# A change to a kernel

A Trainium2 kernel in raw Bass. Each change is traced through the code before it is run; then its result is given, and at the end why.

## The inputs

From the reference program:

~~~python
kernel_name = 'mk_adaln_ffn_d2_seqx_r4_87d449'
~~~

The reference program's inputs, by name, type and shape:

~~~text
x: float32 [64, 64, 1024]
cond_128: float32 [64, 128]
fside_S_0: float32 [64]
L0_cond_weight: float32 [64, 16, 9]
L0_cond_c_weight: float32 [64, 128]
L0_ffn_weight: float32 [1024, 1024]
L1_cond_W0: float32 [128, 128]
L1_cond_b0: float32 [128]
L1_cond_W1: float32 [128, 128]
L1_cond_b1: float32 [128]
L1_cond_W2: float32 [128, 8]
L1_cond_b2: float32 [8]
L1_cond_weight: float32 [8, 64, 64, 1]
L1_cond_bias_k: float32 [8, 64]
L1_ffn_W: float32 [1024, 1024]
L1_ffn_b: float32 [1024]
L1_ffn_A: float32 [1024, 32]
L1_ffn_Bmat: float32 [32, 1024]
L1_ffn_LiMEs: float32 [8, 32]
~~~

## The kernel

This version passes the check below. Parts that the changes do not touch are left out, as marked.

~~~python
from contextlib import ExitStack
import numpy as np
import concourse.bass as bass
from concourse import mybir
F32 = mybir.dt.float32
F16 = mybir.dt.float16
BF16 = mybir.dt.bfloat16
U32 = mybir.dt.uint32
I32 = mybir.dt.int32
ALU = mybir.AluOpType
ACT = mybir.ActivationFunctionType
AX = mybir.AxisListType
RMAX = bass.bass_isa.ReduceOp.absmax
P = 128
B, CH, L = 64, 64, 1024
GRP, CG = 4, 16
TAPS = 9
PH = 8
MB = L // PH
NT = B // 2
NL = L // P
HALF = L // 2
NK, HID = 8, 128
R, E = 32, 8
NTOK = B * CH
NANCH = NTOK // 2
NJ = NANCH // P
ZW = 64 + R + E
QMAX = 127.0
MAGIC = 12582912.0
EXPMASK = 0x7F800000
TOP = 13
def program(nc, x, cond, fside, w_conv, w_ctx, w_q, mlp_w0, mlp_b0, mlp_w1, mlp_b1, mlp_w2, mlp_b2,
            mix_w, mix_b, w_ffn, b_ffn, w_a, w_b, limes, out):
    ctx = ExitStack()
    with ctx:
        ctx.enter_context(nc.allow_non_contiguous_dma(reason="small weights"))
        def sb(name, shape, dt):
            return ctx.enter_context(nc.sbuf_tensor(name, shape, dt))
        sems = {}
        def sem(name):
            if name not in sems:
                sems[name] = ctx.enter_context(nc.semaphore(name))
            return sems[name]
# ... lines 45 to 54 left out
        kw = mixT[0:NK, :, :].rearrange("k a t -> k (a t)")
        agg = mixb_all[0:B, :, :].rearrange("b a t -> b (a t)").rearrange("b (i o) -> b i o", i=CH)
# ... lines 57 to 69 left out
        ident = sb("ident", [P, P], F32)
# ... lines 71 to 74 left out
        ybias = sb("ybias", [P, B, GRP], F32)
        fside_b = sb("fside_b", [P, GRP], F32)
# ... lines 77 to 85 left out
        mb2_b = sb("mb2_b", [B, NK], F32)
        mixb_k = sb("mixb_k", [NK, CH], F32)
        agg_b = sb("agg_b", [B, CH], F32)
# ... lines 89 to 91 left out
        att = sb("att", [B, NK], F32)
        att_e = sb("att_e", [B, NK], F32)
        att_s = sb("att_s", [B, 4], F32)
        attT = sb("attT", [NK, B], F32)
# ... lines 96 to 104 left out
        w_max = sb("w_max", [P, 6], F32)
        w_exp = sb("w_exp", [P, 6], F32)
# ... lines 107 to 123 left out
        limes_nat = sb("limes_nat", [E, R], F32)
        limesT = sb("limesT", [R, E], F32)
# ... lines 126 to 143 left out
        ps = ctx.enter_context(nc.psum_tensor("ps", [P, 8 * 512], F32))
        def bank(n, k=1):
            return ps[:, n * 512:(n + k) * 512]
        ps_ph, ps_conv, ps_acc, ps_mix, ps_tr, ps_small = bank(0), bank(1, 2), bank(3, 2), bank(5), bank(6), bank(7)
        ps_trb = ps_tr.bitcast(BF16)
        agg_dram = nc.dram_tensor("agg_scratch", [B, CH, CH], F32, kind="Internal").ap()
        aggb_dram = nc.dram_tensor("aggb_scratch", [B * CH], F32, kind="Internal").ap()
        x2_dram = nc.dram_tensor("x2_scratch", [NT, P, 2 * L], F16, kind="Internal").ap()
        xb_dram = nc.dram_tensor("xb_scratch", [NT, P, L], F32, kind="Internal").ap()
        def w_halves(i, c):
            t = 4 * i + c if isinstance(i, int) else NT
            return range(8 * t, 8 * t + 8) if t in (0, 1) else ()
        def wq_buf(o):
            return yv[:, :, :].rearrange("p a b -> p (a b)") if o % 2 == 0 else u[:, :]
# ... lines 158 to 160 left out
        def at(i, c, k=1, d=0):
            return i * (4 * k) + (k * c + d)
        def wait(eng, name, val):
            if not isinstance(val, int) or val > 0:
                eng.wait_ge(sem(name), val)
        def bodies(eng, body):
            first = 5
            n = (NT - 1 - first) // 4
            for t in range(-1, first):
                body(0, t, lambda o, t=t: 0 <= t + o < NT)
            with eng.Fori(0, n) as i:
                for c in range(first, first + 4):
                    body(i, c, lambda o: True)
            for t in range(first + 4 * n, NT + 4):
                body(n, t - 4 * n, lambda o, t=t: 0 <= t + o < NT)
# ... lines 176 to 181 left out
                sp.dma_start(fside_b[:, g:g + 1], fside[g * CG:(g + 1) * CG].rearrange("(a c) -> a c", a=1).to_broadcast([PH, CG])).then_inc(sem("fside_loaded"), 16)
# ... lines 183 to 185 left out
            sp.dma_start(limes_nat[:, :], limes).then_inc(sem("limes_loaded"), 16)
            sp.dma_start(b_rank, w_b).then_inc(sem("limes_loaded"), 16)
# ... lines 188 to 195 left out
            sp.wait_ge(sem("conv_wT_ready"), 2)
# ... lines 197 to 200 left out
            sp.wait_ge(sem("agg_ready"), 8)
            sp.dma_start(agg_dram, agg).then_inc(sem("agg_saved"), 16)
            sp.wait_ge(sem("agg_b_ready"), 1)
# ... lines 204 to 211 left out
            def step(i, c, load=True, xb_out=True, x2_out=True):
                if load:
                    wait(sp, "x1_ready", at(i, c, 2, -6))
                    sp.dma_start(x_in[:, c % 4, :], x_t[at(i, c)]).then_inc(sem(f"x_loaded{c % 4}"), 16)
                if x2_out:
                    wait(sp, "lo_ready", at(i, c, 2, -8))
                    sp.dma_start(x2_dram[at(i, c, 1, -5)],
                                 x2_cols[:, (c + 1) % 2].rearrange("p h c t -> p (h c t)")).then_inc(sem(f"x2_saved{(c + 1) % 2}"), 16)
                if xb_out:
                    wait(sp, "xb_ready", at(i, c, 1, -3))
                    sp.dma_start(xb_dram[at(i, c, 1, -4)], xb[:, c % 2, :]).then_inc(sem(f"xb_saved{c % 2}"), 16)
# ... lines 223 to 232 left out
            def fetch(i, c):
                wait(sp, "h_ready", at(i, c, 1, -3))
                sp.dma_start(x2_in[:, c % 4].rearrange("p h c t -> p (h c t)"), x2_dram[at(i, c)]).then_inc(sem(f"x2_loaded{c % 4}"), 16)
                wait(sp, "out_ready", at(i, c, 2, -6))
                sp.dma_start(xb_in[:, c % 4, :], xb_dram[at(i, c)]).then_inc(sem(f"xb_loaded{c % 4}"), 16)
# ... lines 238 to 243 left out
        def _(pe):
# ... lines 245 to 251 left out
            tr(ps_small[:, 0:B], cond_nat[:, :], ident[0:B, 0:B])
            tr(ps_small[:, B:B + CH], w_ctx_nat[:, :], ident[0:CH, 0:CH]).then_inc(sem("condT_psum"), 1)
            pe.wait_ge(sem("condT_ready"), 3)
            for g in range(GRP):
                last = mm(ps_small[:, 128 + g * B:128 + (g + 1) * B], w_ctx_rep[:, g].rearrange("p a c -> p (a c)"),
                          condT[:, :], start=True, stop=True)
            last.then_inc(sem("ctx_psum"), 1)
            pe.wait_ge(sem("mlp_loaded"), 16 * 6)
            mm(ps_mix[:, 0:B], mw0[:, :], condT[:, :], start=True, stop=True).then_inc(sem("mlp_psum"), 1)
            pe.wait_ge(sem("h_act"), 1)
            mm(ps_mix[:, 64:64 + B], mw1[:, :], h0[:, :], start=True, stop=True).then_inc(sem("mlp_psum"), 1)
            pe.wait_ge(sem("h_act"), 2)
            mm(ps_mix[0:B, 128:128 + NK], h1[:, :], mw2[:, :], start=True, stop=True).then_inc(sem("mlp_psum"), 1)
            pe.wait_ge(sem("att_ready"), 1)
            tr(ps_mix[0:NK, 192:192 + B], att[:, :], ident[0:B, 0:B]).then_inc(sem("mlp_psum"), 1)
            pe.wait_ge(sem("attT_ready"), 1)
            pe.wait_ge(sem("kw_loaded"), 32)
            pe.wait_ge(sem("conv_wT_ready"), 2)
            for n in range(8):
                if n >= 4:
                    pe.wait_ge(sem("agg_ready"), n - 3)
                mm(bank(1 + n % 4)[0:B, :], attT[:, :], kw[:, n * 512:(n + 1) * 512], start=True, stop=True).then_inc(sem("agg_psum"), 1)
            pe.wait_ge(sem("ybias_ready"), 1)
            mm(ps_small[0:B, 0:CH], attT[:, :], mixb_k[:, :], start=True, stop=True).then_inc(sem("agg_b_psum"), 1)
            for o in range(NL):
                pe.wait_ge(sem("wq_ready"), o + 1)
                if o >= 2:
                    pe.wait_ge(sem("wqT_ready"), o - 1)
                bk = (ps_tr if o % 2 == 0 else ps_ph).bitcast(BF16)
                q = yq if o % 2 == 0 else yqT
                qv = q[:, :, :].rearrange("p a b -> p (a b)").rearrange("p (m e) -> p e m", e=PH)
                for p in range(PH):
                    last = tr(bk[:, p * P:(p + 1) * P], qv[:, p, :], identb[:, :])
                last.then_inc(sem("wqT_psum"), 1)
            pe.wait_ge(sem("agg_ready"), 8)
            for o in range(NL):
                last = mm(ps_acc[:, o * P:(o + 1) * P], wq_scale[:, o:o + 1].to_broadcast([P, P]), ident[:, :], start=True, stop=True)
            last.then_inc(sem("wsc_psum"), 1)
            pe.wait_ge(sem("limes_loaded"), 32)
            pe.wait_ge(sem("agg_b_ready"), 1)
            tr(ps_small[0:R, 0:E], limes_nat[:, :], ident[0:E, 0:E]).then_inc(sem("limesT_psum"), 1)
            pe.wait_ge(sem("limesT_ready"), 1)
            pe.wait_ge(sem("wqT_ready"), NL)
            def dense_weights(i, c):
                for n in w_halves(i, c):
                    if n == 0:
                        pe.wait_ge(sem("wsc_ready"), 1)
                        for a in range(4):
                            pe.wait_ge(sem(f"w_loaded{a}"), 16)
                    if n >= 2:
                        pe.wait_ge(sem("w_lo_ready"), n - 1)
                    for o in range(4):
                        last = tr(ps_acc[:, (n % 2) * HALF + o * P:(n % 2) * HALF + (o + 1) * P],
                                  w_nat[:, 4 * (n % 2) + o, (n // 2) * P:(n // 2 + 1) * P], ident[:, :])
                    last.then_inc(sem("wT_psum"), 1)
            def phases(i, c, s):
                if s == 0:
                    wait(pe, "blk_ready", at(i, c, 1, 1))
                    wait(pe, "ph_ready", at(i, c, 4, 0))
                else:
                    wait(pe, "ph_ready", at(i, c, 4, 2))
                bk = ps_ph.rearrange("p (q m) -> p q m", q=4)
                for m in range(4):
                    last = tr(bk[:, :, m * 32:(m + 1) * 32], x_blk[:, m, s].rearrange("p e c -> p (e c)"), ident[:, :])
                last.then_inc(sem("ph_psum"), 1)
            def conv(i, c):
                wait(pe, "ph_ready", at(i, c, 4, 4))
                wait(pe, "yb_ready", at(i, c))
                for g in range(GRP):
                    o = ps_conv[:, g * 2 * MB:(g + 1) * 2 * MB]
                    w = conv_w[:, g].rearrange("p v c -> p (v c)")
                    xg = x_ph[:, g % 2, g // 2:GRP:2, :]
                    mm(o, w[:, P:2 * P], xg[:, :, 0:MB], start=True, stop=False)
                    last = mm(o, w[:, 0:P], xg[:, :, 1:MB + 1], start=False, stop=True)
                last.then_inc(sem("conv_ready"), 1)
            def max_rows(i, c):
                wait(pe, "rowmax_ready", at(i, c, 1, 1))
                wait(pe, "z_ready", at(i, c, 1, -3))
                tr(ps_small[0:8, 0:P], rowmax[:, :], ident[:, :]).then_inc(sem("rowmaxT_ready"), 1)
            def max_back(i, c):
                wait(pe, "chanmax_ready", at(i, c, 1, 1))
                mm(ps_small[:, 128:136], chanmax_rep[:, :, :].rearrange("p a c -> p (a c)"), ident[0:8, 0:8], start=True, stop=True)
                mm(ps_small[:, 144:144 + CG], set_rows[:, :], chanmax[:, :], start=True, stop=True).then_inc(sem("max_psum"), 1)
            def tokens_out(i, c):
                wait(pe, "yq_ready", at(i, c, 1, 1))
                for s in range(8):
                    last = tr(ps_trb[:, s * P:(s + 1) * P], yq[:, s, :], identb[:, :])
                last.then_inc(sem("yqT_psum"), 1)
            def int_product(i, c, h):
                wait(pe, "yqT_ready", at(i, c, 1, 1))
                if isinstance(i, int) and at(i, c) == 0 and h == 0:
                    pe.wait_ge(sem("w_lo_ready"), 2 * NL)
                wait(pe, "f_ready", at(i, c, 2, h - 1))
                for p in range(PH):
                    last = mm(ps_acc[:, h * HALF:(h + 1) * HALF], yqT[:, p, :], wqT[:, p, h * HALF:(h + 1) * HALF],
                              start=p == 0, stop=p == PH - 1)
                last.then_inc(sem("acc_ready"), 1)
            def mix(i, c, h):
                if isinstance(i, int) and at(i, c) == 0 and h == 0:
                    pe.wait_ge(sem("mixT_loaded"), 32)
                wait(pe, "x1_ready", at(i, c, 2, 1 + h))
                wait(pe, "u_ready", at(i, c, 2, h))
                for k in range(4):
                    ck = 4 * h + k
                    last = mm(ps_mix[:, k * P:(k + 1) * P], x1[:, c % 2, ck * P:(ck + 1) * P], mixT[:, at(i, c), :],
                              start=True, stop=True)
                last.then_inc(sem("mix_ready"), 1)
# ... lines 359 to 371 left out
            def body(i, c, on):
# ... lines 373 to 388 left out
                if on(-2):
                    int_product(i, c - 2, 1)
                if on(1):
                    phases(i, c + 1, 1)
                if on(-1):
                    tokens_out(i, c - 1)
                dense_weights(i, c)
            pe.wait_ge(sem("conv_w_ready"), 16 * PH)
            pe.wait_ge(sem("x_ph_zeroed"), 2)
            bodies(pe, body)
            ps_h, ps_g = bank(0, 4), bank(4, 4)
            pe.wait_ge(sem("z_ready"), NT)
            anchors = zT.rearrange("p (j a e) -> p j a e", a=P, e=2)
# ... lines 402 to 405 left out
            def dense(i, c):
                wait(pe, f"x2_loaded{c % 4}", i * 16 + 16 * (c // 4 + 1))
                for h in range(2):
                    wait(pe, "out_ready", at(i, c, 2, h - 3))
                    o = ps_h[:, (c % 2) * L + h * HALF:(c % 2) * L + (h + 1) * HALF]
                    for k in range(NL):
                        for n, (a, w) in enumerate(((0, 0), (0, 1), (1, 0))):
                            mm(o, x2_in[:, c % 4, a, k, :], ffn_wT[:, w, k, h * HALF:(h + 1) * HALF],
                               start=k == 0 and n == 0, stop=k == NL - 1 and n == 2)
            def delta(i, c):
                wait(pe, "z_parts_ready", at(i, c, 1, 1))
                wait(pe, "out_ready", at(i, c, 2, -2))
                for h in range(2):
                    last = mm(bank(4 + 2 * (c % 2) + h), z_parts[:, c % 2, :], b_parts[:, h * HALF:(h + 1) * HALF], start=True, stop=True)
                last.then_inc(sem("h_ready"), 1)
# ... lines 421 to 441 left out
        def _(act):
            A = nc.scalar.activation
            for dst, src in ((mw0[:, :], mlp_w0), (mw1[:, :], mlp_w1), (mw2[:, :], mlp_w2),
# ... lines 445 to 447 left out
                act.dma_start(dst, src).then_inc(sem("mlp_loaded"), 16)
            act.dma_start(kw, mix_w.rearrange("k o i a -> k (o i a)")).then_inc(sem("kw_loaded"), 16)
            act.dma_start(mixb_k[:, :], mix_b).then_inc(sem("kw_loaded"), 16)
            act.wait_ge(sem("conv_wT_psum"), 1)
            A(conv_wT[:, :, 0:8, :].rearrange("p g k o -> p k g o"), ps_conv[0:CG, 0:512].rearrange("p (k g o) -> p k g o", k=8, g=GRP), ACT.Copy).then_inc(sem("conv_wT_ready"), 1)
            A(conv_wT[:, :, 8, :], ps_conv[0:CG, 512:576].rearrange("p (g o) -> p g o", g=GRP), ACT.Copy).then_inc(sem("conv_wT_ready"), 1)
            act.wait_ge(sem("condT_psum"), 1)
            A(condT[:, :], ps_small[:, 0:B], ACT.Copy).then_inc(sem("condT_ready"), 1)
            A(w_ctxT[:, :], ps_small[:, B:B + CH], ACT.Copy).then_inc(sem("w_ctxT_ready"), 1)
            act.wait_ge(sem("w_ctxT_ready"), 1)
            for g in range(GRP):
                last = A(w_ctx_rep[:, g], w_ctxT[:, g * CG:(g + 1) * CG].unsqueeze(1).to_broadcast([P, PH, CG]), ACT.Copy)
            last.then_inc(sem("condT_ready"), 2)
            act.wait_ge(sem("mlp_psum"), 1)
            A(h0[:, :], ps_mix[:, 0:B], ACT.Gelu, bias=mb01[:, 0:1]).then_inc(sem("h_act"), 1)
            act.wait_ge(sem("mlp_psum"), 2)
            A(h1[:, :], ps_mix[:, 64:64 + B], ACT.Gelu, bias=mb01[:, 1:2]).then_inc(sem("h_act"), 1)
            act.wait_ge(sem("att_logits_ready"), 2)
            A(att_e[:, :], att[:, :], ACT.Exp, bias=att_s[:, 0:1]).then_inc(sem("att_exp_ready"), 1)
            act.wait_ge(sem("mlp_psum"), 4)
            A(attT[:, :], ps_mix[0:NK, 192:192 + B], ACT.Copy).then_inc(sem("attT_ready"), 1)
            for n in range(8):
                act.wait_ge(sem("agg_psum"), n + 1)
                A(agg[:, :, 8 * n:8 * n + 8].rearrange("b i o -> b o i"),
                  bank(1 + n % 4)[0:B, :].rearrange("b (o i) -> b o i", o=8), ACT.Copy).then_inc(sem("agg_ready"), 1)
            for o in range(NL + 1):
                if o < NL:
                    act.wait_ge(sem("wq_inv_ready"), o + 1)
                    if o >= 2:
                        act.wait_ge(sem("wq_ready"), o - 1)
                    A(wq_buf(o), wq_nat[:, o * L:(o + 1) * L], ACT.Copy, scale=wq_inv[:, o:o + 1]).then_inc(sem("wq_scaled"), 1)
                if o >= 1:
                    act.wait_ge(sem("wqT_psum"), o)
                    bk = (ps_tr if (o - 1) % 2 == 0 else ps_ph).bitcast(BF16)
                    A(wqT[:, :, (o - 1) * P:o * P], bk.rearrange("p (e c) -> p e c", e=PH), ACT.Copy).then_inc(sem("wqT_ready"), 1)
            act.wait_ge(sem("wsc_psum"), 1)
            A(wsc_b[:, :], ps_acc, ACT.Copy).then_inc(sem("wsc_ready"), 1)
            act.wait_ge(sem("limesT_psum"), 1)
            A(limesT[:, :], ps_small[0:R, 0:E], ACT.Copy).then_inc(sem("limesT_ready"), 1)
            def dense_weights(i, c):
                for n in w_halves(i, c):
                    if n == 0:
                        act.wait_ge(sem("w_scale_ready"), 2)
                    act.wait_ge(sem("wT_psum"), n + 1)
                    h = slice((n % 2) * HALF, (n % 2 + 1) * HALF)
                    A(ffn_wT[:, 0, n // 2, h], ps_acc[:, h], ACT.Copy, scale=w_up[:, 0:1]).then_inc(sem("w_hi_ready"), 1)
            def phase_rows(i, c, s):
                wait(act, "ph_psum", at(i, c, 2, s + 1))
                bk = ps_ph.rearrange("p (q m) -> p q m", q=4)
                A(x_ph[0:64, s, :, 0:MB], bk[0:64], ACT.Copy).then_inc(sem("ph_ready"), 1)
                A(x_ph[64:128, s, :, 1:MB + 1], bk[64:128], ACT.Copy).then_inc(sem("ph_ready"), 1)
            def scale_rows(i, c):
                wait(act, "yinv_ready", at(i, c, 1, 1))
                wait(act, "yq_ready", at(i, c))
                for s in range(8):
                    last = A(yv[:, s, :], yb[:, c % 2, s, :], ACT.Copy, scale=yinv[:, s:s + 1])
                last.then_inc(sem("yv_ready"), 1)
            def tokens_sb(i, c):
                wait(act, "yqT_psum", at(i, c, 1, 1))
                A(yqT[:, :, :].rearrange("m p (s c) -> m s p c", s=8),
                  ps_trb.rearrange("m (s p c) -> m s p c", s=8, p=PH), ACT.Copy).then_inc(sem("yqT_ready"), 1)
            def high(i, c, h):
                wait(act, "u_ready", at(i, c, 2, 1 + h))
                if h == 0:
                    wait(act, "t_ready", at(i, c, 1, 1))
                    if not isinstance(i, int) or 4 * i + c >= 2:
                        wait(act, f"x2_saved{c % 2}", i * 32 + 16 * (c // 2))
                    wait(act, "z_psum", at(i, c, 1, -1))
                A(x2_cols[:, c % 2, 0, 4 * h:4 * h + 4, :].rearrange("p c t -> p (c t)"), u[:, h * HALF:(h + 1) * HALF],
                  ACT.Copy, scale=t_pair[:, c % 4, 0:1]).then_inc(sem("hi_ready"), 1)
            def rank_low(i, c):
                wait(act, "z_psum", at(i, c, 1, 1))
                wait(act, "z_ready", at(i, c))
                A(z_lo[:, :], ps_small[64:ZW, 256:384], ACT.Copy, scale=t_pair[64:ZW, c % 4, 1:2]).then_inc(sem("z_lo_ready"), 1)
            def row_sums(i, c):
                wait(act, "x1_ready", at(i, c, 2, 2))
                wait(act, "x1max_all_ready", at(i, c))
                A(abs_junk[:, :], x1[:, c % 2, :], ACT.Abs, accum_out=x1max[:, :]).then_inc(sem("x1max_ready"), 1)
            def body(i, c, on):
# ... lines 527 to 535 left out
                    high(i, c - 3, 1)
                if on(-4):
                    rank_low(i, c - 4)
                if on(1):
                    phase_rows(i, c + 1, 0)
                    phase_rows(i, c + 1, 1)
                dense_weights(i, c)
            act.wait_ge(sem("x_ph_zeroed"), 2)
            bodies(act, body)
            act.wait_ge(sem("gate_in_ready"), 1)
            A(gate[:, 3], gate[:, 2], ACT.Exp).then_inc(sem("gate_exp_ready"), 1)
            act.wait_ge(sem("gate_in_ready"), 2)
            A(gate[:, 5], gate[:, 5], ACT.Exp, scale=-2.0).then_inc(sem("gate_exp_ready"), 1)
            act.wait_ge(sem("gateT_psum"), 1)
            for s in range(2):
                act.wait_ge(sem(f"x2_saved{s}"), 16 * (NT // 2))
            A(gateT[:, :], bank(4, 4)[0:E, :], ACT.Copy).then_inc(sem("gateT_ready"), 1)
            def store(i, c):
                wait(act, "out_ready", at(i, c, 2, 2))
                act.dma_start(out_t[at(i, c)], o_sb[:, c % 2, :]).then_inc(sem(f"out_saved{c % 2}"), 16)
# ... lines 556 to 561 left out
        def _(pool):
            g = nc.gpsimd
            g.memset(ident[:, :], 0.0).then_inc(sem("ident_zero"), 1)
            g.memset(identb[:, :], 0.0).then_inc(sem("ident_zero"), 1)
            g.memset(set_rows[:, :], 1.0).then_inc(sem("ident_zero"), 1)
            pool.wait_ge(sem("ident_zero"), 3)
            for m in (ident, identb):
                g.affine_select(out=m[:, :], in_=m[:, :], compare_op=ALU.not_equal, fill=1.0, base=0,
                                pattern=[[-1, P]], channel_multiplier=1).then_inc(sem("ident_ready"), 1)
            g.affine_select(out=set_rows[:, :], in_=set_rows[:, :], compare_op=ALU.is_ge, fill=0.0, base=0,
                            pattern=[[1, P]], channel_multiplier=-CG).then_inc(sem("set_rows_half"), 1)
            pool.wait_ge(sem("set_rows_half"), 1)
            g.affine_select(out=set_rows[:, :], in_=set_rows[:, :], compare_op=ALU.is_ge, fill=0.0, base=CG - 1,
                            pattern=[[-1, P]], channel_multiplier=CG).then_inc(sem("ident_ready"), 1)
            g.memset(conv_w[:, :, :, :], 0.0).then_inc(sem("conv_w_zeroed"), 1)
            pool.wait_ge(sem("conv_w_zeroed"), 1)
            g.memset(x_ph[0:64, :, :, MB:MB + 1], 0.0).then_inc(sem("x_ph_zeroed"), 1)
            pool.wait_ge(sem("x_ph_zeroed"), 1)
            g.memset(x_ph[64:128, :, :, 0:1], 0.0).then_inc(sem("x_ph_zeroed"), 1)
            pool.wait_ge(sem("x_ph_zeroed"), 2)
            pool.wait_ge(sem("agg_psum"), 8)
            for e in range(2):
                g.memset(mixT[e * CH:(e + 1) * CH, :, (1 - e) * CH:(2 - e) * CH], 0.0).then_inc(sem("mixT_zeroed"), 1)
                pool.wait_ge(sem("mixT_zeroed"), e + 1)
            pool.wait_ge(sem("w_max_ready"), 6)
            g.partition_all_reduce(w_exp[:, :], w_max[:, :], P, RMAX).then_inc(sem("w_max_all"), 1)
            def tile_max(i, c):
                wait(pool, "x1max_ready", at(i, c, 1, 1))
                wait(pool, "t_ready", at(i, c))
                g.tensor_tensor(pool_turn[:, 1:2], pool_turn[:, 0:1], pool_turn[:, 0:1], ALU.add)
                g.partition_all_reduce(x1max_all[:, :], x1max[:, :], P, RMAX).then_inc(sem("x1max_all_ready"), 1)
            def with_bias(i, c):
                wait(pool, "x1_ready", at(i, c, 2, 2))
                if isinstance(i, int) and at(i, c) == 0:
                    pool.wait_ge(sem("w_lo_ready"), 2 * NL)
                if not isinstance(i, int) or 4 * i + c >= 2:
                    wait(pool, f"xb_saved{c % 2}", i * 32 + 16 * (c // 2))
                g.tensor_tensor(xb[:, c % 2, :], x1[:, c % 2, :], bias_b[:, :], ALU.add).then_inc(sem("xb_ready"), 1)
            def add_layer0(i, c, h):
                wait(pool, "f_ready", at(i, c, 2, h + 1))
                if isinstance(i, int) and at(i, c) == 1 and h == 0:
                    pool.wait_ge(sem("b_parts_ready"), 2)
                if h == 0:
                    wait(pool, "mix_ready", at(i, c, 2, -2))
                    wait(pool, "x1max_ready", at(i, c, 1, -1))
                s = slice(h * HALF, (h + 1) * HALF)
                g.tensor_tensor(x1[:, c % 2, s], x_in[:, c % 4, s], f16[:, s], ALU.add).then_inc(sem("x1_ready"), 1)
            def body(i, c, on):
                if on(-3):
                    tile_max(i, c - 3)
                    with_bias(i, c - 3)
                if on(-2):
                    add_layer0(i, c - 2, 0)
                    add_layer0(i, c - 2, 1)
            g.memset(pool_turn[:, :], 0.0).then_inc(sem("pool_turn_ready"), 1)
            pool.wait_ge(sem("pool_turn_ready"), 1)
            pool.wait_ge(sem("bias_loaded"), 16)
            bodies(pool, body)
            pool.wait_ge(sem("gmax_ready"), 2)
            g.partition_all_reduce(gmx[:, 2:4], gmx[:, 0:2], P, RMAX).then_inc(sem("gmax_all"), 1)
            pool.wait_ge(sem("z_max_ready"), 4)
            g.partition_all_reduce(z_exp[:, :], z_max[:, :], P, RMAX).then_inc(sem("z_max_all_ready"), 1)
        @block.vector
        def _(dve):
            v = nc.vector
            chain = [0]
            def link(ins):
                chain[0] += 1
                ins.then_inc(sem("vector_chain"), 1)
                dve.wait_ge(sem("vector_chain"), chain[0])
            dve.wait_ge(sem("ident_ready"), 3)
            v.tensor_reduce(chan_mask[:, :], ident[:, :].rearrange("p (s c) -> p c s", c=CG), AX.X, ALU.add).then_inc(sem("masks_ready"), 1)
            dve.wait_ge(sem("ctx_psum"), 1)
            dve.wait_ge(sem("fside_loaded"), 16 * GRP)
            v.tensor_tensor(ybias[:, :, :].rearrange("p b g -> p g b"), ps_small[:, 128:128 + GRP * B].rearrange("p (g b) -> p g b", g=GRP),
                            fside_b[:, :].unsqueeze(2).to_broadcast([P, GRP, B]), ALU.add).then_inc(sem("ybias_ready"), 1)
            dve.wait_ge(sem("mlp_psum"), 3)
            v.tensor_tensor(att[:, :], ps_mix[0:B, 128:128 + NK], mb2_b[:, :], ALU.add).then_inc(sem("att_logits_ready"), 1)
            dve.wait_ge(sem("att_logits_ready"), 1)
            v.tensor_reduce(att_s[:, 0:1], att[:, :], AX.X, ALU.max, negate=True).then_inc(sem("att_logits_ready"), 1)
            dve.wait_ge(sem("att_exp_ready"), 1)
            link(v.tensor_reduce(att_s[:, 1:2], att_e[:, :], AX.X, ALU.add))
            link(v.reciprocal(att_s[:, 2:3], att_s[:, 1:2]))
            v.tensor_scalar(att[:, :], att_e[:, :], att_s[:, 2:3], None, ALU.mult).then_inc(sem("att_ready"), 1)
            for o in range(NL + 1):
                if o < NL:
                    dve.wait_ge(sem(f"wq_loaded{o}"), 16)
                    link(v.tensor_reduce(wq_max[:, o:o + 1], wq_nat[:, o * L:(o + 1) * L], AX.X, ALU.max, apply_absolute_value=True))
                    link(v.tensor_scalar(wq_scale[:, o:o + 1], wq_max[:, o:o + 1], 1.0 / QMAX, 1e-30, ALU.mult, ALU.max))
                    v.reciprocal(wq_inv[:, o:o + 1], wq_scale[:, o:o + 1]).then_inc(sem("wq_inv_ready"), 1)
                if o >= 1:
                    dve.wait_ge(sem("wq_scaled"), o)
                    if o >= 3:
                        dve.wait_ge(sem("wqT_psum"), o - 2)
                    q = yq if o % 2 == 1 else yqT
                    v.tensor_scalar(q[:, :, :].rearrange("p a b -> p (a b)"), wq_buf(o - 1), MAGIC, -MAGIC, ALU.add, ALU.add).then_inc(sem("wq_ready"), 1)
            dve.wait_ge(sem("agg_b_psum"), 1)
            v.tensor_copy(agg_b[:, :], ps_small[0:B, 0:CH]).then_inc(sem("agg_b_ready"), 1)
            def weight_scales():
                link(v.memset(w_max[:, :], 0.0))
                dve.wait_ge(sem("limes_loaded"), 32)
                v.tensor_reduce(w_max[0:E, 2:3], limes_nat[:, :], AX.X, ALU.max, apply_absolute_value=True).then_inc(sem("w_max_ready"), 1)
                v.tensor_reduce(w_max[0:R, 3:4], b_rank[:, :], AX.X, ALU.max, apply_absolute_value=True).then_inc(sem("w_max_ready"), 1)
                dve.wait_ge(sem("a_loaded"), 16)
                v.tensor_reduce(w_max[:, 1:2], a_nat[:, :, :], AX.XY, ALU.max, apply_absolute_value=True).then_inc(sem("w_max_ready"), 1)
                dve.wait_ge(sem("kw_flat_loaded"), 16)
                v.tensor_reduce(w_max[:, 4:5], kw_flat[:, :], AX.X, ALU.max, apply_absolute_value=True).then_inc(sem("w_max_ready"), 1)
                v.tensor_reduce(w_max[0:NK, 5:6], mixb_k[:, :], AX.X, ALU.max, apply_absolute_value=True).then_inc(sem("w_max_ready"), 1)
                for a in range(4):
                    dve.wait_ge(sem(f"w_loaded{a}"), 16)
                    last = v.tensor_reduce(w_part[:, a:a + 1], w_nat[:, 2 * a:2 * a + 2, :], AX.XY, ALU.max, apply_absolute_value=True)
                link(last)
                v.tensor_reduce(w_max[:, 0:1], w_part[:, :], AX.X, ALU.max).then_inc(sem("w_max_ready"), 1)
                dve.wait_ge(sem("w_max_all"), 1)
                v.tensor_scalar(scal[:, 0:1], w_exp[:, 4:5], float(CH), None, ALU.mult)
                v.tensor_scalar(scal[:, 1:2], w_exp[:, 5:6], 1e-20, None, ALU.add)
                link(v.tensor_scalar(w_exp[:, 0:4], w_exp[:, 0:4], 1e-20, None, ALU.max))
                link(v.tensor_scalar(w_exp[:, 0:4].bitcast(U32), w_exp[:, 0:4].bitcast(U32), EXPMASK, None, ALU.bitwise_and))
                v.tensor_scalar(w_up[:, :].bitcast(I32), w_exp[:, 0:4].bitcast(I32), -1.0, float((254 + TOP) << 23),
                                ALU.mult, ALU.add).then_inc(sem("w_scale_ready"), 1)
                v.tensor_scalar(w_down[:, :].bitcast(I32), w_exp[:, 0:4].bitcast(I32), float(-(TOP << 23)), None,
                                ALU.add).then_inc(sem("w_scale_ready"), 1)
                dve.wait_ge(sem("w_scale_ready"), 2)
            def dense_weights(i, c):
                for n in w_halves(i, c):
                    dve.wait_ge(sem("w_hi_ready"), n + 1)
                    h = slice((n % 2) * HALF, (n % 2 + 1) * HALF)
                    v.scalar_tensor_tensor(ffn_wT[:, 1, n // 2, h], ps_acc[:, h], w_up[:, 0:1], ffn_wT[:, 0, n // 2, h],
                                           ALU.mult, ALU.subtract).then_inc(sem("w_lo_ready"), 1)
            def rank_weights():
                dve.wait_ge(sem("w_lo_ready"), 2 * NL)
                link(v.memset(z_w[:, :, :], 0.0))
                link(v.tensor_scalar(z_w[:, :, 0:R], a_nat[:, :, :], w_up[:, 1:2], None, ALU.mult))
                v.scalar_tensor_tensor(z_w[:, :, 64:64 + R], a_nat[:, :, :], w_up[:, 1:2], z_w[:, :, 0:R], ALU.mult, ALU.subtract)
                v.tensor_copy(z_w[:, :, R:R + E], ffn_wT[:, 0, :, 0:E])
                v.tensor_copy(z_w[:, :, 64 + R:64 + R + E], ffn_wT[:, 1, :, 0:E]).then_inc(sem("z_w_ready"), 1)
                for n in (0, 2):
                    last = v.tensor_scalar(b_parts[n * R:(n + 1) * R, :], b_rank[:, :], w_up[0:R, 3:4], None, ALU.mult)
                link(last)
                v.scalar_tensor_tensor(b_parts[R:2 * R, :], b_rank[:, :], w_up[0:R, 3:4], b_parts[0:R, :], ALU.mult, ALU.subtract).then_inc(sem("b_parts_ready"), 1)
                v.tensor_scalar(limes_n[:, :], limes_nat[:, :], w_up[0:E, 2:3], 2.0 ** -(TOP + 1), ALU.mult, ALU.mult).then_inc(sem("b_parts_ready"), 1)
            def blocks(i, c):
                wait(dve, f"x_loaded{c % 4}", i * 16 + 16 * (c // 4 + 1))
                wait(dve, "ph_psum", at(i, c, 2, 0))
                for a in range(4):
                    last = v.transpose(x_blk[:, a].rearrange("p s e c -> p e s c"),
                                       x_in[:, c % 4, a * 256:(a + 1) * 256].rearrange("p (m e) -> p e m", e=PH))
                last.then_inc(sem("blk_ready"), 1)
            def conv_bias(i, c):
                wait(dve, "conv_ready", at(i, c, 1, 1))
                wait(dve, "yv_ready", at(i, c, 1, -1))
                v.tensor_tensor(yb[:, c % 2].rearrange("p (b g) m -> p b g m", b=2), ps_conv.rearrange("p (g b m) -> p b g m", g=GRP, b=2),
                                ybias[:, bass.ds(at(i, c, 2), 2), :].unsqueeze(3).to_broadcast([P, 2, GRP, MB]), ALU.add).then_inc(sem("yb_ready"), 1)
            def row_max(i, c):
                wait(dve, "yb_ready", at(i, c, 1, 1))
                v.tensor_reduce(rowmax[:, :], yb[:, c % 2], AX.X, ALU.max, apply_absolute_value=True).then_inc(sem("rowmax_ready"), 1)
            def tile_scale(i, c):
                wait(dve, "x1max_all_ready", at(i, c, 1, 1))
                v.tensor_scalar(bound[:, 0:1], x1max_all[:, :], scal[:, 0:1], scal[:, 1:2], ALU.mult, ALU.add).then_inc(sem("bound_ready"), 1)
                wait(dve, "bound_ready", at(i, c, 2, 1))
                v.tensor_scalar(bound[:, 1:2].bitcast(U32), bound[:, 0:1].bitcast(U32), EXPMASK, None, ALU.bitwise_and).then_inc(sem("bound_ready"), 1)
                wait(dve, "bound_ready", at(i, c, 2, 2))
                v.tensor_scalar(t_pair[:, c % 4, 0:1].bitcast(I32), bound[:, 1:2].bitcast(I32), -1.0, float((254 + TOP) << 23), ALU.mult, ALU.add).then_inc(sem("t_half"), 1)
                v.tensor_scalar(t_pair[:, c % 4, 1:2].bitcast(I32), bound[:, 1:2].bitcast(I32), float(-(TOP << 23)), None, ALU.add).then_inc(sem("t_half"), 1)
                wait(dve, "t_half", at(i, c, 2, 2))
                v.tensor_copy(t_all[:, at(i, c), :], t_pair[:, c % 4, :]).then_inc(sem("t_ready"), 1)
            def rank_out(i, c):
                wait(dve, "z_lo_ready", at(i, c, 1, 1))
                v.scalar_tensor_tensor(zT[0:R + E, bass.ds(at(i, c, P), P)], ps_small[0:R + E, 256:384], t_pair[0:R + E, c % 4, 1:2],
                                       z_lo[:, :], ALU.mult, ALU.add).then_inc(sem("z_ready"), 1)
            def chan_max(i, c):
                wait(dve, "rowmaxT_ready", at(i, c, 1, 1))
                v.tensor_reduce(chanmax[:, :], ps_small[0:8, 0:P].rearrange("p (a c) -> p c a", a=PH), AX.X, ALU.max).then_inc(sem("chanmax_half"), 1)
                wait(dve, "chanmax_half", at(i, c, 1, 1))
                v.tensor_copy(chanmax_rep[:, :, :], chanmax[:, :].unsqueeze(1).to_broadcast([8, PH, CG])).then_inc(sem("chanmax_ready"), 1)
            def scales(i, c):
                wait(dve, "max_psum", at(i, c, 1, 1))
                v.tensor_scalar(yscale[:, :], ps_small[:, 128:136], 1.0 / QMAX, 1e-30, ALU.mult, ALU.max).then_inc(sem("yscale_ready"), 1)
                v.tensor_tensor_reduce(tok_junk[:, :], ps_small[:, 144:144 + CG], chan_mask[:, :], scale=1.0 / QMAX, scalar=0.0,
                                       op0=ALU.mult, op1=ALU.add, accum_out=tok_scale[:, c % 4:c % 4 + 1]).then_inc(sem("tok_scale_ready"), 1)
                wait(dve, "yscale_ready", at(i, c, 1, 1))
                wait(dve, "yv_ready", at(i, c))
                v.reciprocal(yinv[:, :], yscale[:, :]).then_inc(sem("yinv_ready"), 1)
            def mixed(i, c, h):
                if isinstance(i, int) and at(i, c) == 0 and h == 0:
                    dve.wait_ge(sem("mixb_all_loaded"), 16)
                wait(dve, "mix_ready", at(i, c, 2, h + 1))
                wait(dve, "hi_ready", at(i, c, 2, h - 1))
                v.tensor_tensor(u[:, h * HALF:(h + 1) * HALF].rearrange("p (k t) -> p k t", k=4),
                                ps_mix.rearrange("p (k t) -> p k t", k=4),
                                mixb_all[:, bass.ds(at(i, c), 1), :].to_broadcast([P, 4, P]), ALU.add).then_inc(sem("u_ready"), 1)
            def low(i, c, h):
                wait(dve, "hi_ready", at(i, c, 2, h + 1))
                v.scalar_tensor_tensor(x2_cols[:, c % 2, 1, 4 * h:4 * h + 4, :].rearrange("p k t -> p (k t)"), u[:, h * HALF:(h + 1) * HALF],
                                       t_pair[:, c % 4, 0:1], x2_cols[:, c % 2, 0, 4 * h:4 * h + 4, :].rearrange("p k t -> p (k t)"),
                                       ALU.mult, ALU.subtract).then_inc(sem("lo_ready"), 1)
            def layer0(i, c, h):
                wait(dve, "acc_ready", at(i, c, 2, h + 1))
                wait(dve, "tok_scale_ready", at(i, c, 1, 1))
                wait(dve, "x1_ready", at(i, c, 2, h - 1))
                s = slice(h * HALF, (h + 1) * HALF)
                v.scalar_tensor_tensor(f16[:, s], ps_acc[:, s], tok_scale[:, c % 4:c % 4 + 1], wsc_b[:, s], ALU.mult, ALU.mult).then_inc(sem("f_ready"), 1)
            def rounded(i, c):
                wait(dve, "yv_ready", at(i, c, 1, 1))
                wait(dve, "yqT_psum", at(i, c))
                v.tensor_scalar(yq[:, :, :].rearrange("p s m -> p (s m)"), yv[:, :, :].rearrange("p s m -> p (s m)"), MAGIC, -MAGIC,
                                ALU.add, ALU.add).then_inc(sem("yq_ready"), 1)
            def body(i, c, on):
# ... lines 770 to 792 left out
                if on(0):
                    row_max(i, c)
                if on(-2):
                    layer0(i, c - 2, 1)
                if isinstance(i, int) and 4 * i + c == -1:
                    weight_scales()
                dense_weights(i, c)
                if isinstance(i, int) and 4 * i + c == 1:
                    rank_weights()
            bodies(dve, body)
            ps_g = bank(4, 4)
            dve.wait_ge(sem("logits_psum"), 1)
            h_log, d_log, lg, ex, pr, mk, wt, gt = (gate[:, n] for n in range(8))
            flat = lambda a: a.rearrange("p j e -> p (j e)")
            link(v.tensor_scalar(flat(h_log), ps_g[:, 0:NJ * E], w_down[:, 0:1], None, ALU.mult))
            link(v.tensor_tensor(h_log, h_log, bias_b[:, 0:E].unsqueeze(1).to_broadcast([P, NJ, E]), ALU.add))
            v.tensor_scalar(flat(d_log), ps_g[:, 512:512 + NJ * E], w_down[:, 1:2], None, ALU.mult).then_inc(sem("logits_read"), 1)
            v.tensor_reduce(gmx[:, 0:1], h_log, AX.XY, ALU.max, apply_absolute_value=True).then_inc(sem("gmax_ready"), 1)
            dve.wait_ge(sem("logits_read"), 1)
            v.tensor_reduce(gmx[:, 1:2], d_log, AX.XY, ALU.max, apply_absolute_value=True).then_inc(sem("gmax_ready"), 1)
            dve.wait_ge(sem("gmax_all"), 1)
            link(v.tensor_scalar(gmx[:, 4:6], gmx[:, 2:4], 1e-6, None, ALU.max))
# ... lines 815 to 818 left out
            link(v.tensor_reduce(gsm[:, 0, :], lg, AX.X, ALU.max))
            v.tensor_tensor(lg, lg, gsm[:, 0, :].unsqueeze(2).to_broadcast([P, NJ, E]), ALU.subtract).then_inc(sem("gate_in_ready"), 1)
            dve.wait_ge(sem("gate_exp_ready"), 1)
            link(v.tensor_reduce(gsm[:, 1, :], ex, AX.X, ALU.add))
# ... lines 823 to 851 left out
            def rank_cols(i, c):
                wait(dve, "h_ready", at(i, c, 1, -1))
                ztile, up = zT[0:R, bass.ds(at(i, c, P), P)], z_up[0:R, bass.ds(at(i, c), 1)]
                v.tensor_scalar(z_scaled[:, c % 2, :], ztile, up, None, ALU.mult).then_inc(sem("z_high"), 1)
                for n in range(2):
                    v.tensor_scalar(z_parts[n * R:(n + 1) * R, c % 2, :], ztile, up, None, ALU.mult).then_inc(sem("z_high"), 1)
                wait(dve, "z_high", at(i, c, 3, 3))
                v.tensor_tensor(z_parts[2 * R:3 * R, c % 2, :], z_scaled[:, c % 2, :], z_parts[0:R, c % 2, :], ALU.subtract).then_inc(sem("z_parts_ready"), 1)
# ... lines 860 to 889 left out
_INS = ['x', 'cond_128', 'fside_S_0', 'L0_cond_weight', 'L0_cond_c_weight', 'L0_ffn_weight', 'L1_cond_W0', 'L1_cond_b0',
        'L1_cond_W1', 'L1_cond_b1', 'L1_cond_W2', 'L1_cond_b2', 'L1_cond_weight', 'L1_cond_bias_k', 'L1_ffn_W', 'L1_ffn_b',
        'L1_ffn_A', 'L1_ffn_Bmat', 'L1_ffn_LiMEs']
def kernel(**inputs):
# ... lines 894 to 899 left out
    for name in _INS:
        a = _np.ascontiguousarray(inputs[name])
        arrays[f"in_{name}"] = a
        args.append(nc.dram_tensor(f"in_{name}", a.shape, _mybir.dt.from_np(a.dtype), kind="ExternalInput").ap())
    args.append(nc.dram_tensor("out", (B, CH, L), F32, kind="ExternalOutput").ap())
# ... lines 905 to 908 left out
~~~

## The check

Each version is built for the chip and then run in the instruction-level simulator with its race detector on. The run must end, and the outputs must be finite and agree with the reference within bounds. A version can fail by a data race, a semaphore race, a deadlock, NaN or inf, wrong values, a read of memory that it has not written, or a refusal by the build. The simulator fills memory that was never written with NaN and refuses most reads of bytes that still belong to an earlier tile. The race detector takes semaphore waits and drains, with what follows from them, as order. Queue order serves between TensorE's matmuls and transposes, except in the row-tile case below; on another engine it does not order a compute instruction's write after an earlier compute instruction's read, whatever the distance. It also counts as data races, when nothing orders them, two engines on one PSUM bank and 32-partition quadrant, reads included; two matmuls from different row tiles of one tiling mode into one bank and quadrant; and two Pool instructions in which different Q7 cores both read or both write the same 16 partitions, the cores being counted from each operand's start partition. A wait on an engine's compute instruction covers its earlier compute instructions. Most reads of SBUF or PSUM bytes last written under another tensor's name are refused, padding included.

## Change 1, to the kernel above

~~~diff
--- before.py
+++ after.py
@@ -262,17 +262,6 @@
             mm(ps_mix[:, 64:64 + B], mw1[:, :], h0[:, :], start=True, stop=True).then_inc(sem("mlp_psum"), 1)
             pe.wait_ge(sem("h_act"), 2)
             mm(ps_mix[0:B, 128:128 + NK], h1[:, :], mw2[:, :], start=True, stop=True).then_inc(sem("mlp_psum"), 1)
-            pe.wait_ge(sem("att_ready"), 1)
-            tr(ps_mix[0:NK, 192:192 + B], att[:, :], ident[0:B, 0:B]).then_inc(sem("mlp_psum"), 1)
-            pe.wait_ge(sem("attT_ready"), 1)
-            pe.wait_ge(sem("kw_loaded"), 32)
-            pe.wait_ge(sem("conv_wT_ready"), 2)
-            for n in range(8):
-                if n >= 4:
-                    pe.wait_ge(sem("agg_ready"), n - 3)
-                mm(bank(1 + n % 4)[0:B, :], attT[:, :], kw[:, n * 512:(n + 1) * 512], start=True, stop=True).then_inc(sem("agg_psum"), 1)
-            pe.wait_ge(sem("ybias_ready"), 1)
-            mm(ps_small[0:B, 0:CH], attT[:, :], mixb_k[:, :], start=True, stop=True).then_inc(sem("agg_b_psum"), 1)
             for o in range(NL):
                 pe.wait_ge(sem("wq_ready"), o + 1)
                 if o >= 2:
@@ -283,15 +272,25 @@
                 for p in range(PH):
                     last = tr(bk[:, p * P:(p + 1) * P], qv[:, p, :], identb[:, :])
                 last.then_inc(sem("wqT_psum"), 1)
-            pe.wait_ge(sem("agg_ready"), 8)
             for o in range(NL):
                 last = mm(ps_acc[:, o * P:(o + 1) * P], wq_scale[:, o:o + 1].to_broadcast([P, P]), ident[:, :], start=True, stop=True)
             last.then_inc(sem("wsc_psum"), 1)
-            pe.wait_ge(sem("limes_loaded"), 32)
-            pe.wait_ge(sem("agg_b_ready"), 1)
-            tr(ps_small[0:R, 0:E], limes_nat[:, :], ident[0:E, 0:E]).then_inc(sem("limesT_psum"), 1)
-            pe.wait_ge(sem("limesT_ready"), 1)
             pe.wait_ge(sem("wqT_ready"), NL)
+            pe.wait_ge(sem("conv_wT_ready"), 2)
+            pe.wait_ge(sem("ybias_ready"), 1)
+            def mixing_weights():
+                pe.wait_ge(sem("att_ready"), 1)
+                tr(ps_mix[0:NK, 192:192 + B], att[:, :], ident[0:B, 0:B]).then_inc(sem("mlp_psum"), 1)
+                pe.wait_ge(sem("attT_ready"), 1)
+                pe.wait_ge(sem("kw_loaded"), 32)
+                mm(ps_small[0:B, 0:CH], attT[:, :], mixb_k[:, :], start=True, stop=True).then_inc(sem("agg_b_psum"), 1)
+                for n in range(8):
+                    if n >= 2:
+                        pe.wait_ge(sem("agg_ready"), n - 1)
+                    mm(bank(5 + n % 2)[0:B, :], attT[:, :], kw[:, n * 512:(n + 1) * 512], start=True, stop=True).then_inc(sem("agg_psum"), 1)
+                pe.wait_ge(sem("limes_loaded"), 32)
+                pe.wait_ge(sem("agg_b_ready"), 1)
+                tr(ps_small[0:R, 0:E], limes_nat[:, :], ident[0:E, 0:E]).then_inc(sem("limesT_psum"), 1)
             def dense_weights(i, c):
                 for n in w_halves(i, c):
                     if n == 0:
@@ -325,6 +324,8 @@
                     last = mm(o, w[:, 0:P], xg[:, :, 1:MB + 1], start=False, stop=True)
                 last.then_inc(sem("conv_ready"), 1)
             def max_rows(i, c):
+                if isinstance(i, int) and at(i, c) == 0:
+                    pe.wait_ge(sem("limesT_ready"), 1)
                 wait(pe, "rowmax_ready", at(i, c, 1, 1))
                 wait(pe, "z_ready", at(i, c, 1, -3))
                 tr(ps_small[0:8, 0:P], rowmax[:, :], ident[:, :]).then_inc(sem("rowmaxT_ready"), 1)
@@ -333,6 +334,8 @@
                 mm(ps_small[:, 128:136], chanmax_rep[:, :, :].rearrange("p a c -> p (a c)"), ident[0:8, 0:8], start=True, stop=True)
                 mm(ps_small[:, 144:144 + CG], set_rows[:, :], chanmax[:, :], start=True, stop=True).then_inc(sem("max_psum"), 1)
             def tokens_out(i, c):
+                if isinstance(i, int) and at(i, c) == 0:
+                    pe.wait_ge(sem("agg_ready"), 8)
                 wait(pe, "yq_ready", at(i, c, 1, 1))
                 for s in range(8):
                     last = tr(ps_trb[:, s * P:(s + 1) * P], yq[:, s, :], identb[:, :])
@@ -392,6 +395,8 @@
                     phases(i, c + 1, 1)
                 if on(-1):
                     tokens_out(i, c - 1)
+                if isinstance(i, int) and 4 * i + c == 0:
+                    mixing_weights()
                 dense_weights(i, c)
             pe.wait_ge(sem("conv_w_ready"), 16 * PH)
             pe.wait_ge(sem("x_ph_zeroed"), 2)
@@ -464,12 +469,6 @@
             A(h1[:, :], ps_mix[:, 64:64 + B], ACT.Gelu, bias=mb01[:, 1:2]).then_inc(sem("h_act"), 1)
             act.wait_ge(sem("att_logits_ready"), 2)
             A(att_e[:, :], att[:, :], ACT.Exp, bias=att_s[:, 0:1]).then_inc(sem("att_exp_ready"), 1)
-            act.wait_ge(sem("mlp_psum"), 4)
-            A(attT[:, :], ps_mix[0:NK, 192:192 + B], ACT.Copy).then_inc(sem("attT_ready"), 1)
-            for n in range(8):
-                act.wait_ge(sem("agg_psum"), n + 1)
-                A(agg[:, :, 8 * n:8 * n + 8].rearrange("b i o -> b o i"),
-                  bank(1 + n % 4)[0:B, :].rearrange("b (o i) -> b o i", o=8), ACT.Copy).then_inc(sem("agg_ready"), 1)
             for o in range(NL + 1):
                 if o < NL:
                     act.wait_ge(sem("wq_inv_ready"), o + 1)
@@ -482,8 +481,15 @@
                     A(wqT[:, :, (o - 1) * P:o * P], bk.rearrange("p (e c) -> p e c", e=PH), ACT.Copy).then_inc(sem("wqT_ready"), 1)
             act.wait_ge(sem("wsc_psum"), 1)
             A(wsc_b[:, :], ps_acc, ACT.Copy).then_inc(sem("wsc_ready"), 1)
-            act.wait_ge(sem("limesT_psum"), 1)
-            A(limesT[:, :], ps_small[0:R, 0:E], ACT.Copy).then_inc(sem("limesT_ready"), 1)
+            def mixing_weights():
+                act.wait_ge(sem("mlp_psum"), 4)
+                A(attT[:, :], ps_mix[0:NK, 192:192 + B], ACT.Copy).then_inc(sem("attT_ready"), 1)
+                for n in range(8):
+                    act.wait_ge(sem("agg_psum"), n + 1)
+                    A(agg[:, :, 8 * n:8 * n + 8].rearrange("b i o -> b o i"),
+                      bank(5 + n % 2)[0:B, :].rearrange("b (o i) -> b o i", o=8), ACT.Copy).then_inc(sem("agg_ready"), 1)
+                act.wait_ge(sem("limesT_psum"), 1)
+                A(limesT[:, :], ps_small[0:R, 0:E], ACT.Copy).then_inc(sem("limesT_ready"), 1)
             def dense_weights(i, c):
                 for n in w_halves(i, c):
                     if n == 0:
@@ -539,6 +545,8 @@
                 if on(1):
                     phase_rows(i, c + 1, 0)
                     phase_rows(i, c + 1, 1)
+                if isinstance(i, int) and 4 * i + c == 0:
+                    mixing_weights()
                 dense_weights(i, c)
             act.wait_ge(sem("x_ph_zeroed"), 2)
             bodies(act, body)
@@ -631,32 +639,36 @@
                 dve.wait_ge(sem("vector_chain"), chain[0])
             dve.wait_ge(sem("ident_ready"), 3)
             v.tensor_reduce(chan_mask[:, :], ident[:, :].rearrange("p (s c) -> p c s", c=CG), AX.X, ALU.add).then_inc(sem("masks_ready"), 1)
-            dve.wait_ge(sem("ctx_psum"), 1)
-            dve.wait_ge(sem("fside_loaded"), 16 * GRP)
-            v.tensor_tensor(ybias[:, :, :].rearrange("p b g -> p g b"), ps_small[:, 128:128 + GRP * B].rearrange("p (g b) -> p g b", g=GRP),
-                            fside_b[:, :].unsqueeze(2).to_broadcast([P, GRP, B]), ALU.add).then_inc(sem("ybias_ready"), 1)
-            dve.wait_ge(sem("mlp_psum"), 3)
-            v.tensor_tensor(att[:, :], ps_mix[0:B, 128:128 + NK], mb2_b[:, :], ALU.add).then_inc(sem("att_logits_ready"), 1)
-            dve.wait_ge(sem("att_logits_ready"), 1)
-            v.tensor_reduce(att_s[:, 0:1], att[:, :], AX.X, ALU.max, negate=True).then_inc(sem("att_logits_ready"), 1)
-            dve.wait_ge(sem("att_exp_ready"), 1)
-            link(v.tensor_reduce(att_s[:, 1:2], att_e[:, :], AX.X, ALU.add))
-            link(v.reciprocal(att_s[:, 2:3], att_s[:, 1:2]))
-            v.tensor_scalar(att[:, :], att_e[:, :], att_s[:, 2:3], None, ALU.mult).then_inc(sem("att_ready"), 1)
+            def attention():
+                dve.wait_ge(sem("ctx_psum"), 1)
+                dve.wait_ge(sem("fside_loaded"), 16 * GRP)
+                v.tensor_tensor(ybias[:, :, :].rearrange("p b g -> p g b"), ps_small[:, 128:128 + GRP * B].rearrange("p (g b) -> p g b", g=GRP),
+                                fside_b[:, :].unsqueeze(2).to_broadcast([P, GRP, B]), ALU.add).then_inc(sem("ybias_ready"), 1)
+                dve.wait_ge(sem("mlp_psum"), 3)
+                v.tensor_tensor(att[:, :], ps_mix[0:B, 128:128 + NK], mb2_b[:, :], ALU.add).then_inc(sem("att_logits_ready"), 1)
+                dve.wait_ge(sem("att_logits_ready"), 1)
+                v.tensor_reduce(att_s[:, 0:1], att[:, :], AX.X, ALU.max, negate=True).then_inc(sem("att_logits_ready"), 1)
+                dve.wait_ge(sem("att_exp_ready"), 1)
+                link(v.tensor_reduce(att_s[:, 1:2], att_e[:, :], AX.X, ALU.add))
+                link(v.reciprocal(att_s[:, 2:3], att_s[:, 1:2]))
+                v.tensor_scalar(att[:, :], att_e[:, :], att_s[:, 2:3], None, ALU.mult).then_inc(sem("att_ready"), 1)
             for o in range(NL + 1):
                 if o < NL:
                     dve.wait_ge(sem(f"wq_loaded{o}"), 16)
                     link(v.tensor_reduce(wq_max[:, o:o + 1], wq_nat[:, o * L:(o + 1) * L], AX.X, ALU.max, apply_absolute_value=True))
                     link(v.tensor_scalar(wq_scale[:, o:o + 1], wq_max[:, o:o + 1], 1.0 / QMAX, 1e-30, ALU.mult, ALU.max))
                     v.reciprocal(wq_inv[:, o:o + 1], wq_scale[:, o:o + 1]).then_inc(sem("wq_inv_ready"), 1)
+                if o == 1:
+                    attention()
                 if o >= 1:
                     dve.wait_ge(sem("wq_scaled"), o)
                     if o >= 3:
                         dve.wait_ge(sem("wqT_psum"), o - 2)
                     q = yq if o % 2 == 1 else yqT
                     v.tensor_scalar(q[:, :, :].rearrange("p a b -> p (a b)"), wq_buf(o - 1), MAGIC, -MAGIC, ALU.add, ALU.add).then_inc(sem("wq_ready"), 1)
-            dve.wait_ge(sem("agg_b_psum"), 1)
-            v.tensor_copy(agg_b[:, :], ps_small[0:B, 0:CH]).then_inc(sem("agg_b_ready"), 1)
+            def mixing_bias():
+                dve.wait_ge(sem("agg_b_psum"), 1)
+                v.tensor_copy(agg_b[:, :], ps_small[0:B, 0:CH]).then_inc(sem("agg_b_ready"), 1)
             def weight_scales():
                 link(v.memset(w_max[:, :], 0.0))
                 dve.wait_ge(sem("limes_loaded"), 32)
@@ -796,6 +808,8 @@
                     layer0(i, c - 2, 1)
                 if isinstance(i, int) and 4 * i + c == -1:
                     weight_scales()
+                if isinstance(i, int) and 4 * i + c == 0:
+                    mixing_bias()
                 dense_weights(i, c)
                 if isinstance(i, int) and 4 * i + c == 1:
                     rank_weights()
~~~

### Trace

1. The diff, in its order.
 - PE prologue: the att transpose, the eight `agg_psum` matmuls (banks 1 to 4) and the `agg_b_psum` matmul (bank 7) leave.
 - PE after the wq loop: the `agg_ready` 8 wait and the limes transpose leave; waits on `conv_wT_ready` 2 and `ybias_ready` 1 come in. `mixing_weights()` holds the moved work, its eight agg matmuls now on banks 5 and 6.
 - PE `max_rows` gains `limesT_ready` 1 at tile 0; `tokens_out` gains `agg_ready` 8 at tile 0.
 - PE body: `mixing_weights()` at `4 * i + c == 0`, after `phases(i, c + 1, 1)` and `tokens_out`.
 - ACT: the attT copy, agg copies and limesT copy move into `mixing_weights()`, called at 0 after `phase_rows(i, c + 1, 1)`.
 - DVE: ybias and the softmax become `attention()`, called at `o == 1`; the `agg_b` copy becomes `mixing_bias()`, called at 0.
 - SP and Pool: no edits.

2. The DVE prologue. At o = 0 the DVE waits `wq_loaded0` and issues `wq_inv_ready` 1. At o = 1 it issues `wq_inv_ready` 2, then runs `attention()`, which waits `ctx_psum` 1, `fside_loaded` 64, `mlp_psum` 3 and later `att_exp_ready` 1. Does this cross with ACT? ACT reaches `act.wait_ge(sem("att_logits_ready"), 2)` after h0 and h1, which need only `mlp_psum` 1 and 2. PE issues those three matmuls before any wq transpose. ACT gives `att_exp_ready` before its wq loop, and the DVE then goes on to `wq_scaled` 1. No cycle there. The `link` counter rises in program order, so its values still match.

3. PSUM in the prologue. The wq transposes use `ps_tr` (bank 6) and `ps_ph` (bank 0), while the DVE reads ps_mix (bank 5) and ps_small (bank 7) in `attention()`. PE writes neither of those two during the wq loop, and its next writes there follow `ybias_ready` 1 and `att_ready` 1. The wsc matmuls write banks 3 and 4; with the agg matmuls moved to banks 5 and 6, nothing else printed uses banks 3 and 4 at that time. `wq_scale` is covered: PE has waited `wq_ready` 8, and that increment comes from the DVE after its scale writes. These places close.

4. Who else waits on the moved semaphores? `agg_psum` is waited on by ACT in `mixing_weights()` and by Pool, in an unchanged line before its loop:
 `pool.wait_ge(sem("agg_psum"), 8)`
 After it Pool clears mixT, whose first partitions hold `kw`, and then runs
 `pool.wait_ge(sem("w_max_ready"), 6)` and
 `g.partition_all_reduce(w_exp[:, :], w_max[:, :], P, RMAX).then_inc(sem("w_max_all"), 1)`.
 So `w_max_all` 1 now comes only after all eight agg matmuls, which PE issues in its body at t = 0. `agg_ready` is waited on by SP, before `sp.dma_start(agg_dram, agg)`, and by PE.

5. Who needs `w_max_all`? The DVE, in `weight_scales()`: `dve.wait_ge(sem("w_max_all"), 1)`. The call is `if isinstance(i, int) and 4 * i + c == -1: weight_scales()`. `bodies` begins with `for t in range(-1, first)` and calls `body(0, t, ...)`, so at the first trip i = 0, c = -1 and the condition holds. The DVE therefore stops inside its t = -1 body until Pool has done the all-reduce. Question: can PE reach the eighth agg matmul while the DVE stands there?

6. PE at t = -1. `on(1)` is true, since t + 1 = 0. `phases(0, 0, s)` waits `blk_ready` at(0, 0, 1, 1) = 1 for s = 0 and `ph_ready` 2 for s = 1. ACT's `phase_rows(0, 0, 0)` and `(0, 0, 1)` take `ph_ready` to 4. The DVE call to `blocks` lies in lines left out, but tile 0 must be transposed by some trip; if it comes ahead of `weight_scales()` in the t = -1 body, PE gets through this trip.

7. PE at t = 0. The printed tail of the body is `if on(1): phases(i, c + 1, 1)`, then `if on(-1): tokens_out(i, c - 1)` (false, 0 - 1 < 0), then `mixing_weights()`. `phases(0, 1, 1)` waits `ph_ready` at(0, 1, 4, 2) = 4 * 1 + 2 = 6. Value so far: 4. The next two increments come from ACT's `phase_rows(0, 1, 0)`, which waits `ph_psum` at(0, 1, 2, 1) = 3. The third `ph_psum` increment comes from `phases` with c = 1, s = 0, which waits `blk_ready` at(0, 1, 1, 1) = 2. So PE needs `blk_ready` 2, the DVE's `blocks` for tile 1, before it can reach `mixing_weights()`.

8. Can the DVE issue `blocks` for tile 1 before it stops? The call's offset is unseen, but it is bounded. `bodies` starts at t = -1, and a body handles tile t + o when `0 <= t + o < NT`. Tile 0 must be handled at some t ≥ -1, so the offset o is at most 1; with o = 2 tile 0 would need t = -2, which does not exist. With o ≤ 1, tile 1 comes at t ≥ 0, after `weight_scales()` at t = -1. There is a second bound: `blocks` itself waits `ph_psum` at(i, c, 2, 0), which for tile 1 is 2, fitting a call one trip after tile 0's.

9. Other gates point the same way. If PE calls `max_rows` for tile 0 in this trip ahead of the tail, it waits `rowmax_ready` 1, which the DVE gives from `row_max` at t = 0, also behind `weight_scales()`. Its added wait on `limesT_ready` 1 would stand before the `mixing_weights()` that starts that transpose; the place of the call is in left-out lines, so this is not counted. `mixing_weights()` further needs `agg_b_ready` 1 from `mixing_bias()` at DVE t = 0 for the limes transpose, but that lies after the eight agg matmuls.

10. The cycle, written out:
 - DVE, t = -1: waits `w_max_all` 1 and so cannot transpose tile 1.
 - Pool: gives it only after `agg_psum` 8.
 - PE: gives `agg_psum` only in `mixing_weights()` at t = 0, after `phases(0, 1, 1)` with `ph_ready` 6.
 - ACT: gives `ph_ready` 5 and 6 only after `ph_psum` 3.
 - PE: gives `ph_psum` 3 only after `blk_ready` 2.
 - DVE: gives `blk_ready` 2 at t ≥ 0, after `weight_scales()`.
 Before the change the eight agg matmuls stood in PE's prologue and needed only ACT's `agg_ready` and the DVE's prologue, so Pool was released before the loop. No other printed instruction increments `agg_psum` or `w_max_all`. The Trainium skill's hang page names an unsatisfiable set of semaphore waits as a usual cause of a kernel hang, which is this shape.

11. Remaining places, briefly. Banks 5 and 6 in `mixing_weights()` alternate with `agg_ready` n - 1 for n ≥ 2, which protects each bank's previous contents: n = 2 waits 1, n = 7 waits 6. The attT copy from bank 5 is ordered by `attT_ready` before the first agg matmul there. `tokens_out` at tile 0 waits `agg_ready` 8 before writing bank 6. The new operands are matmul outputs on partitions 0 to 31 of one bank and ACT reads of PSUM, as before. SP also holds at `agg_ready` 8, so any tile load issued behind it would wait too; whether the first loads stand ahead of it is in left-out lines, and the cycle does not need it.

12. Weighing. No data race was found in the moved prologue. The wait cycle of step 10 holds on every schedule, and the run stops at it in the first two trips before any output is written. The forecast is that this version does not end: a deadlock between DVE, Pool, PE and ACT.

Verdict before the run: it deadlocks (chance of passing: 3 in 100).

### Result

The version failed with a data race.

~~~text
RaceCondition: Single-core race (core 0)
READ(mixb_k) without proper synchronization with prior op WRITE(mixb_k) that updates kw_loaded to 32, but this READ only waited on kw_loaded >= 0. The prior op is SDMA packets on HWDGE queue of Activation (qActDynamicHW) engines 0,1,2,3,4,5,6,7 (#7 on engine 0).
Prior Instruction I-2224 : ACT DMACopy out=[dt.float32@mixb_k_set:[[64, 8], [1, 64]]] in=[dt.float32@in_L1_cond_bias_k_set:[[64, 8], [1, 64]]] queue=qActDynamicHW mode=Copy oob_is_err=True cce_op=AluOpType.bypass single_packet=False ant_dge_precooked=True  update:S[kw_loaded]+=16
Current Instruction I-3159 : DVE TensorReduce out=[dt.float32@w_max_set+5:[[6, 8], [1, 1]]] in=[dt.float32@mixb_k_set:[[64, 8], [1, 64]]] op=AluOpType.max axis=AxisListType.X apply_absolute_value=True  update:S[w_max_ready]++1
~~~

## Trying a fix

The message says that I-3159, the DVE `tensor_reduce` of `mixb_k` in `weight_scales()`, is not ordered after the ACT-queue load that takes `kw_loaded` to 32; the reader's wait level is 0. Formerly the DVE waited `agg_b_psum` 1 before that call, and PE gave it after `kw_loaded` 32. Moving the wait into `mixing_bias()` at t = 0 puts it after `weight_scales()` at t = -1. The reduce needs its own `kw_loaded` 32, since a later wait cannot cover it. The cycle of step 10 stands behind: Pool withholds `w_max_all` until `agg_psum` 8. Its all-reduce needs only `w_max_ready` 6, so it belongs ahead of that wait, with a wait on itself before the memset starting at partition 64, where the Q7 cores are counted differently.

~~~diff
--- before.py
+++ after.py
@@ -588,10 +588,11 @@
             g.memset(x_ph[64:128, :, :, 0:1], 0.0).then_inc(sem("x_ph_zeroed"), 1)
             pool.wait_ge(sem("x_ph_zeroed"), 2)
+            pool.wait_ge(sem("w_max_ready"), 6)
+            g.partition_all_reduce(w_exp[:, :], w_max[:, :], P, RMAX).then_inc(sem("w_max_all"), 1)
+            pool.wait_ge(sem("w_max_all"), 1)
             pool.wait_ge(sem("agg_psum"), 8)
             for e in range(2):
                 g.memset(mixT[e * CH:(e + 1) * CH, :, (1 - e) * CH:(2 - e) * CH], 0.0).then_inc(sem("mixT_zeroed"), 1)
                 pool.wait_ge(sem("mixT_zeroed"), e + 1)
-            pool.wait_ge(sem("w_max_ready"), 6)
-            g.partition_all_reduce(w_exp[:, :], w_max[:, :], P, RMAX).then_inc(sem("w_max_all"), 1)
             def tile_max(i, c):
                 wait(pool, "x1max_ready", at(i, c, 1, 1))
@@ -679,4 +680,5 @@
                 dve.wait_ge(sem("kw_flat_loaded"), 16)
                 v.tensor_reduce(w_max[:, 4:5], kw_flat[:, :], AX.X, ALU.max, apply_absolute_value=True).then_inc(sem("w_max_ready"), 1)
+                dve.wait_ge(sem("kw_loaded"), 32)
                 v.tensor_reduce(w_max[0:NK, 5:6], mixb_k[:, :], AX.X, ALU.max, apply_absolute_value=True).then_inc(sem("w_max_ready"), 1)
                 for a in range(4):
~~~

Both `kw_loaded` loads are complete before the reduce, and the full count 32 identifies them. Pool now releases the DVE before the agg matmuls, so tile 1 can be transposed and PE can reach `mixing_weights()`. The mixT clears still follow `agg_psum` 8. The remaining risk is SP: if the first x or weight loads stand behind its `agg_ready` 8 wait in left-out lines, another cycle shows. Another lost indirect order in an unprinted line is possible too. A pass is more likely than not. Chance of passing: 70 in 100.

The patched version passed the check.

The run confirms that the two edits together end the race and let the run finish; it was in the simulator, not on a chip. The patch cures the fault. No run tested the DVE hunk alone, so the cycle stays argued from code. `pool.wait_ge(sem("w_max_all"), 1)` is probably more than needed: `agg_psum` 8 already follows `blk_ready` 2, which the DVE gives after `w_max_all`. The moved mixing work keeps its place.

## Why change 1 failed

In the passing kernel the DVE held no `kw_loaded` wait either. It inherited one: PE waited `kw_loaded` 32 before its agg matmuls, and its wq transposes also stood behind that wait, so the DVE's `wqT_psum` waits carried it too. The deciding rule, on the Trainium skill's DMA page, is that only the full completion increment shows that the data has landed. A chip has no other order here either, so stale bytes could reach `w_max`; how often was not run.

The trace in hindsight. Step 4 asked who else waits on the moved semaphores and followed `agg_psum` and `agg_ready`, but not `agg_b_psum` or `kw_loaded`. Step 5 entered `weight_scales()` only for its `w_max_all` wait and passed over the `mixb_k[:, :]` read printed before it. Listing that function's load waits (`limes_loaded`, `a_loaded`, `kw_flat_loaded`, `w_loaded`) against its inputs would have shown nothing covering `mixb_k`.

Step 12's "No data race was found in the moved prologue" therefore rested on no check of that tensor, and its claim that the run stops at the cycle got the order wrong: the racing read precedes the `w_max_all` wait in the DVE's program. Step 10's "needed only ACT's `agg_ready` and the DVE's prologue" is also false: PE waited `kw_loaded` 32 there too. Step 11 puts the moved matmul outputs on partitions 0 to 31, but the agg matmuls write `[0:B, :]` with B = 64, so partitions 0 to 63; the failure does not turn on that.

The cycle of step 10 follows from the printed code and from the bound that step 8 puts on the `blocks` call, which lies in left-out lines, but the failing run stopped before it, so that deadlock was not run. The patched version does not have it: Pool now does its `w_max_ready` wait and all-reduce ahead of `pool.wait_ge(sem("agg_psum"), 8)`.

To carry over. When a block is moved later together with its waits, check every access that now runs ahead of it on each engine for an earlier conflicting access, such as a DMA load, whose completion that engine had known only through those waits.
